# A change to a kernel

A Trainium2 kernel in raw Bass. Each change is traced through the code before it is run; then its result is given, and at the end why.

## The inputs

From the reference program:

~~~python
kernel_name = 'mk_prb_d1_jaxref_r4_c44b06'
~~~

The reference program's inputs, by name, type and shape:

~~~text
L0_attn_x: float32 [2, 2048, 256]
L0_attn_W_Q: float32 [16, 64, 256]
L0_attn_b_Q: float32 [16, 64]
L0_attn_W_K: float32 [16, 64, 256]
L0_attn_b_K: float32 [16, 64]
L0_attn_W_V: float32 [16, 64, 256]
L0_attn_b_V: float32 [16, 64]
L0_attn_W_O: float32 [16, 256, 64]
L0_attn_b_O: float32 [256]
L0_ffn_router_weight: float32 [32, 256]
L0_ffn_e_score_correction_bias: float32 [32]
L0_ffn_gate_up_proj: float32 [32, 256, 256]
L0_ffn_down_proj: float32 [32, 256, 128]
L0_ffn_shared_gate: float32 [512, 256]
L0_ffn_shared_up: float32 [512, 256]
L0_ffn_shared_down: float32 [256, 512]
~~~

## The kernel

This version passes the check below. Parts that the changes do not touch are left out, as marked.

~~~python
from contextlib import ExitStack
import concourse.bass as bass
from concourse import mybir
F32 = mybir.dt.float32
F32R = mybir.dt.float32r
BF16 = mybir.dt.bfloat16
U32 = mybir.dt.uint32
ALU = mybir.AluOpType
ACT = mybir.ActivationFunctionType
AX = mybir.AxisListType
P = 128
B, T, D = 2, 2048, 256
# ... lines 13 to 15 left out
H, DH = 16, 64
E, K = 32, 8
I, SI = 128, 512
CAP = 512
LIMIT, SCALE, EPS = 7.0, 2.5, 1e-5
CH = 512
# ... lines 22 to 24 left out
SLOTS = E * CAP
def wait_pos(eng, sem, value):
    if not isinstance(value, int) or value > 0:
        eng.wait_ge(sem, value)
def wait_apart(eng, sem, value, passed):
    if isinstance(value, int):
        wait_pos(eng, sem, value)
    else:
        eng.wait_ge(sem, value)
        eng.sem_inc(passed, 1)
class Memory:
    def __init__(self, nc, stack, tag):
        self.nc, self.stack, self.tag = nc, stack, tag
    def sb(self, name, shape, dt=F32):
        return self.stack.enter_context(self.nc.sbuf_tensor(f"{self.tag}_{name}", shape, dt))
    def ps(self, name, shape, dt=F32):
        return self.stack.enter_context(self.nc.psum_tensor(f"{self.tag}_{name}", shape, dt))
    def sem(self, name):
        return self.stack.enter_context(self.nc.semaphore(f"{self.tag}_{name}"))
    def sems(self, name, n):
        return [self.sem(f"{name}{i}") for i in range(n)]
def project_and_route(nc, io, scr, keep, ahead):
    with ExitStack() as stack:
        m = Memory(nc, stack, "pr")
        ps = m.ps("ps", [P, 8, CH])
# ... lines 50 to 79 left out
        earlier = m.sb("earlier", [P, P], BF16)
# ... lines 81 to 130 left out
        sp_waits, pool_waits = m.sem("sp_waits"), m.sem("pool_waits")
        block = stack.enter_context(nc.Block())
        XG = NT // 4
# ... lines 134 to 142 left out
        def _(sp):
# ... lines 144 to 162 left out
            sp.dma_start(scr["ye"][SLOTS:SLOTS + P, :], zeros[:, 0:D]).then_inc(zero_stored, 16)
            def store_qk(c):
                for n, u, is_key, pair in qk_units(c):
                    dst = scr["k"].rearrange("(x a) t -> a x t", a=2) if is_key else scr["q"]
                    wait_apart(sp, qk_lo, n + 1, sp_waits)
# ... lines 168 to 176 left out
            with sp.Fori(0, NC) as c:
                wait_apart(sp, base_done, c + 1, sp_waits)
                sp.dma_start(scr["base"][:, bass.ds(c * TPC, TPC), :], base[:, :, :]).then_inc(base_stored, 16)
            with sp.Fori(ROUTED, NC) as c:
                store_qk(c)
            for t in range(NT):
                for half in range(2):
                    n = 2 * t + half
                    wait_apart(sp, v_summed, n + 1, sp_waits)
# ... lines 186 to 188 left out
            for q in range(2):
                sp.wait_ge(scattered[q], NT // 2 * K * 16)
            for e in range(2):
                load_expert(sp, io, scr, ahead, e, e)
            for n in range(4):
                sp.wait_ge(qk_stored[n], NC * H // 4 * 32)
# ... lines 195 to 199 left out
        def _(pool):
            ident = keep["ident"]
# ... lines 202 to 212 left out
            for g in range(4):
                tiles = slice(g * XG, (g + 1) * XG)
                wait_apart(pool, moments_done, g + 1, pool_waits)
                nc.gpsimd.tensor_scalar(veps[:, tiles], moments[:, tiles, 1], EPS, None, ALU.add
                                        ).then_inc(pool_step, 1)
                wait_apart(pool, pool_step, g + 2, pool_waits)
# ... lines 219 to 227 left out
            def scatter(i):
                for q in range(2):
                    wait_apart(pool, scattered[q], i * (K * 16), pool_waits)
                    nc.gpsimd.tensor_copy(stage_i[:, q, :], keep["index"][:, bass.ds(2 * i + q, 1), :]
                                          .rearrange("p a k -> p (a k)"))
                    nc.gpsimd.tensor_copy(stage_x[:, q, :], xn[:, bass.ds(2 * i + q, 1), :]
                                          .rearrange("p a d -> p (a d)")).then_inc(staged, 1)
                    wait_apart(pool, staged, 2 * i + q + 1, pool_waits)
                    for k in range(K):
                        nc.gpsimd.indirect_dma_start(
                            out=scr["xbuf"][:, :],
                            out_offset=bass.IndirectOffsetOnAxis(ap=stage_i[:, q, k:k + 1], axis=0),
                            in_=stage_x[:, q, :], in_offset=None,
                            bounds_check=SLOTS - 1, oob_is_err=False).then_inc(scattered[q], 16)
# ... lines 242 to 244 left out
            for q in range(2):
                pool.wait_ge(scattered[q], NT // 2 * K * 16)
        @block.scalar
        def _(act):
# ... lines 249 to 253 left out
            for c in range(NC):
                for n in (2 * c, 2 * c + 1):
                    act.wait_ge(xt_ready, n + 1)
                    nc.scalar.copy(xnT[:, n % 2, c * CH:(c + 1) * CH], ps[:, n % 4, :]).then_inc(xnT_done, 1)
# ... lines 258 to 260 left out
            for half in range(2):
                act.wait_ge(scores_turned, (half + 1) * NC // 2)
                nc.scalar.copy(score[:, half * 16:half * 16 + 16, :],
                               ps[:, 4 + half, :].rearrange("p (t e) -> p t e", e=E)).then_inc(score_done, 1)
# ... lines 265 to 285 left out
        def _(dve):
            nc.vector.memset(zeros, 0.0).then_inc(zero_made, 1)
            for g in range(4):
                tiles = range(g * XG, (g + 1) * XG)
# ... lines 290 to 352 left out
            rows = ta[:, 0:K, :].rearrange("p k e -> p (k e)")
            flat = top[:, :, :].rearrange("p t k -> p (t k)")
            link(nc.vector.tensor_scalar(rows, flat, 0.0, float(SLOTS + 1), ALU.is_equal, ALU.mult))
            nc.vector.scalar_tensor_tensor(out=keep["index"][:, :, :].rearrange("p t k -> p (t k)"), in0=rows,
                                           scalar=-1.0, in1=flat, op0=ALU.add, op1=ALU.add
                                           ).then_inc(index_done, 1)
# ... lines 359 to 364 left out
            def shared(c):
                for u in range(4):
# ... lines 367 to 369 left out
                    nc.vector.tensor_tensor(hid[:, u, :], silu_g[:, u % 2, :], ps[:, 2 * (u % 2) + 1, :],
                                            ALU.mult).then_inc(hid_done, 1)
# ... lines 372 to 381 left out
            dve.wait_ge(qk_lo, ROUTED * H)
# ... lines 383 to 389 left out
            for u in range(4):
                dve.wait_ge(qk_stored[u], NC * H // 4 * 32)
            for n in range(2 * NT):
                dve.wait_ge(v_ready, n + 1)
                wait_pos(dve, v_stored[n % 4], (n // 4) * 16)
                nc.vector.tensor_tensor(v_rows[:, n % 4, :], ps[:, n % 4, :],
                                        bv[:, (n % 2) * 512:(n % 2 + 1) * 512], ALU.add).then_inc(v_summed, 1)
        @block.tensor
        def _(pe):
# ... lines 399 to 431 left out
            def counts():
                pe.wait_ge(mask_done, 1)
                for h in range(2):
                    nc.tensor.matmul(ps[:, h, :], earlier[:, :], maskb[:, h * 512:(h + 1) * 512],
                                     start=True, stop=True)
                    last = nc.tensor.matmul(ps[:, 2 + h, :], onesb[:, :], maskb[:, h * 512:(h + 1) * 512],
# ... lines 438 to 441 left out
            def qk(c):
                for n, u, is_key, pair in qk_units(c):
                    w = wk if is_key else wq
                    wait_pos(pe, qk_lo, n - 3)
                    for k in range(DK):
                        last = nc.tensor.matmul(ps[:, 4 + u % 4, :], w[:, k, pair * P:(pair + 1) * P],
                                                xnT[:, k, bass.ds(c * CH, CH)],
                                                start=(k == 0), stop=(k == DK - 1))
                    last.then_inc(qk_ready, 1)
                    if isinstance(c, int) and n == COUNTS_AT:
                        counts()
            def gate_up(c, u):
                wait_pos(pe, hid_done, c * 4 + u - 1)
                for bank, w in ((2 * (u % 2), wg), (2 * (u % 2) + 1, wu)):
                    for k in range(DK):
                        last = nc.tensor.matmul(ps[:, bank, :], w[:, k, u * P:(u + 1) * P],
                                                xnT[:, k, bass.ds(c * CH, CH)],
                                                start=(k == 0), stop=(k == DK - 1))
                last.then_inc(gu_ready, 1)
            def shared(c, following):
                for u in range(1, 4):
                    gate_up(c, u)
                if following:
# ... lines 465 to 467 left out
                for j in range(TPC):
                    for u in range(4):
                        last = nc.tensor.matmul(ps[:, 4 + j // 2, (j % 2) * D:(j % 2 + 1) * D],
# ... lines 471 to 477 left out
            pe.wait_ge(qk_lo, ROUTED * H)
            shared(0, True)
            with pe.Fori(1, NC - 1) as c:
# ... lines 481 to 483 left out
            with pe.Fori(ROUTED, NC) as c:
                qk(c)
            for n in range(2 * NT):
                t, half = n // 2, n % 2
                wait_pos(pe, v_summed, n - 3)
                for k in range(DK):
                    last = nc.tensor.matmul(ps[:, n % 4, :], xnT[:, k, t * P:(t + 1) * P],
                                            wv[:, k, half * 512:(half + 1) * 512],
                                            start=(k == 0), stop=(k == DK - 1))
                last.then_inc(v_ready, 1)
def load_expert(sp, io, scr, ahead, e, q):
    sp.dma_start(ahead["xe"][:, q, :, :], scr["xbuf"][bass.ds(e * CAP, CAP), :]
                 .rearrange("(t p) d -> p t d", p=P)).then_inc(ahead["loaded"][q], 16)
    sp.dma_start(ahead["gu"][:, q, :, :], io["gu"][bass.ds(e, 1), :, :, :]
                 .rearrange("a p k o -> p (a k) o")).then_inc(ahead["loaded"][q], 16)
    sp.dma_start(ahead["dn"][:, q, :], io["dn"][bass.ds(e, 1), :, :]
                 .rearrange("a p d -> p (a d)")).then_inc(ahead["loaded"][q], 16)
def run_experts(nc, io, scr, keep, ahead, start):
    with ExitStack() as stack:
        m = Memory(nc, stack, "ex")
        ps = m.ps("ps", [P, 8, CH])
        CT = CAP // P
        xe, gu, dn, loaded = (ahead[name] for name in ("xe", "gu", "dn", "loaded"))
# ... lines 507 to 510 left out
        hid = m.sb("hid", [P, 2, CAP])
        dn_old = m.sb("dn_old", [P, 2, D])
        ye = m.sb("ye", [P, 2, CT, D])
        turned = m.sem("turned")
        xeT_done = m.sem("xeT_done")
        gu_ready = m.sem("gu_ready")
        gate_done = m.sem("gate_done")
        up_done = m.sem("up_done")
        silu_done = m.sem("silu_done")
        hid_done = m.sem("hid_done")
        dn_kept = m.sem("dn_kept")
        down_ready = m.sem("down_ready")
        ye_done = m.sem("ye_done")
        stored = m.sems("stored", 2)
        sp_waits, pool_waits = m.sem("sp_waits"), m.sem("pool_waits")
        block = stack.enter_context(nc.Block())
        @block.sync
        def _(sp):
            def load(i):
                for q in range(2):
                    e = 2 * i + q
                    wait_apart(sp, turned, 2 * i + q - 1, sp_waits)
# ... lines 533 to 539 stand in the diff
        @block.gpsimd
        def _(pool):
            def store(i):
                for q in range(2):
                    e = 2 * i + q
                    wait_apart(pool, ye_done, 2 * i + q + 1, pool_waits)
                    pool.dma_start(scr["ye"][bass.ds(e * CAP, CAP), :].rearrange("(t p) d -> p t d", p=P),
                                   ye[:, q, :, :]).then_inc(stored[q], 16)
            with pool.Fori(0, E // 2) as i:
                store(i)
            for q in range(2):
                pool.wait_ge(stored[q], E // 2 * 16)
        @block.scalar
        def _(act):
            def turn(i, q):
                n = 2 * i + q
                act.wait_ge(turned, n + 1)
                nc.scalar.copy(xeT[:, q, :, :], ps[:, 0:2, :]).then_inc(xeT_done, 1)
            def down(i, q):
                n = 2 * i + q
                act.wait_ge(down_ready, n + 1)
                wait_pos(act, stored[q], i * 16)
                nc.scalar.copy(ye[:, q, :, :].rearrange("p t d -> p (t d)"),
                               ps[:, 2:4, :].rearrange("p b c -> p (b c)")).then_inc(ye_done, 1)
# ... lines 564 to 567 left out
            for q in range(2):
                turn(0, q)
                silu(0, q)
            def both(i):
                for q in range(2):
                    turn(i, q)
# ... lines 574 to 576 left out
            with act.Fori(2, E // 2) as i:
# ... lines 578 to 581 left out
        def _(dve):
            def hidden(i):
                for q in range(2):
# ... lines 585 to 588 left out
                    nc.vector.tensor_scalar(gate[:, q, :], ps[:, 4 + 2 * q, :], LIMIT, None, ALU.min
                                            ).then_inc(gate_done, 1)
                    nc.vector.tensor_scalar(up[:, q, :], ps[:, 5 + 2 * q, :], LIMIT, -LIMIT, ALU.min, ALU.max
# ... lines 592 to 594 left out
                    nc.vector.tensor_tensor(hid[:, q, :], silu_g[:, q, :], up[:, q, :], ALU.mult
                                            ).then_inc(hid_done, 1)
            hidden(0)
            with dve.Fori(1, E // 2) as i:
                hidden(i)
        @block.tensor
        def _(pe):
            def turn(i, q):
                pe.wait_ge(loaded[q], i * 48 + 48)
                wait_pos(pe, xeT_done, 2 * i + q)
                for k in range(DK):
                    for t in range(CT):
                        last = nc.tensor.transpose(ps[:, k, t * P:(t + 1) * P],
                                                   xe[:, q, t, k * P:(k + 1) * P], keep["ident"][:, :])
                last.then_inc(turned, 1)
            def gate_up(i, q):
# ... lines 611 to 613 left out
                for side in range(2):
                    for k in range(DK):
                        last = nc.tensor.matmul(ps[:, 4 + 2 * q + side, :], gu[:, q, k, side * I:(side + 1) * I],
                                                xeT[:, q, k, :], start=(k == 0), stop=(k == DK - 1))
                last.then_inc(gu_ready, 1)
            def down(i, q):
                n = 2 * i + q
                pe.wait_ge(hid_done, n + 1)
                pe.wait_ge(dn_kept, n + 1)
                wait_pos(pe, ye_done, n)
                for t in range(CT):
                    last = nc.tensor.matmul(ps[:, 2 + t // 2, (t % 2) * D:(t % 2 + 1) * D],
                                            hid[:, q, t * P:(t + 1) * P], dn_old[:, q, :], start=True, stop=True)
                last.then_inc(down_ready, 1)
            for q in range(2):
                turn(0, q)
                gate_up(0, q)
            def both(i):
                for q in range(2):
                    turn(i, q)
                    down(i - 1, q)
                    gate_up(i, q)
            both(1)
            with pe.Fori(2, E // 2) as i:
                both(i)
            for q in range(2):
                down(E // 2 - 1, q)
GT = 4
# ... lines 642 to 666 stand in the diff
        m = Memory(nc, stack, "at")
        ps = m.ps("ps", [P, 8, CH])
        q_hh, q_ll, k_hl, q_loaded, k_loaded = (start[name] for name in ("q_hh", "q_ll", "k_hl",
# ... lines 670 to 676 stand in the diff
        turned_sb = m.sb("turned_sb", [P, 2, TURNED, QD, GT, 32])
        acc = m.sb("acc", [P, TILES, D])
        half_max = m.sb("half_max", [P, 2, 2])
        neg_max = m.sb("neg_max", [P, 2])
        half_sum = m.sb("half_sum", [P, TILES, 2])
        total = m.sb("total", [P, TILES])
        inv = m.sb("inv", [P, TILES])
        g_index = m.sb("g_index", [P, K], U32)
# ... lines 685 to 691 stand in the diff
        late_scored = m.sem("late_scored")
        max_step = m.sem("max_step")
        max_done = m.sem("max_done")
        early_exp = m.sem("early_exp")
        late_exp = m.sem("late_exp")
        blocks_done = m.sem("blocks_done")
        exchanged = m.sems("exchanged", 2)
        diag_done = m.sem("diag_done")
        turned = m.sem("turned")
        copied = m.sem("copied")
        pv_done = m.sem("pv_done")
        oT_done = m.sem("oT_done")
        sum_step = m.sem("sum_step")
        inv_done = m.sem("inv_done")
        projected = m.sem("projected")
        scaled = m.sem("scaled")
        added = m.sem("added")
        base_loaded = m.sems("base_loaded", 4)
        first_stored = m.sems("first_stored", 4)
        out_stored = m.sem("out_stored")
        g_staged = m.sem("g_staged")
        gathered = m.sems("gathered", 2)
        g_scaled = m.sem("g_scaled")
        g_added = m.sem("g_added")
# ... lines 716 to 722 stand in the diff
                back = [(s - 1) // GT, (s - PV_LAG) // GT, (s - OUT_LAG) // GT]
# ... lines 724 to 756 stand in the diff
        def _(sp):
            def next_q(b, h, g):
# ... lines 759 to 768 stand in the diff
                sp.dma_start(v[:, first:end, :],
# ... lines 770 to 776 stand in the diff
                group = (b * H + h) * GROUPS + g
                wait_apart(sp, pv_done, GT * (group - 1), sp_waits)
# ... lines 779 to 819 stand in the diff
        @block.gpsimd
        def _(pool):
            def row(k):
                return rows_first[:, k, :] if k < K // 2 else rows_last[:, k - K // 2, :]
            def load_base(b, t):
# ... lines 825 to 910 stand in the diff
                    banks, done = LATE, late_scored
                for u, bank in enumerate(range(*banks)):
                    c = 2 * half + u
                    for q, first in ((q_hh, True), (q_ll, False)):
                        last = nc.tensor.matmul(ps[:, bank, :], q[:, g % 2, j * P:(j + 1) * P],
                                                k_hl[:, side, c * CH:(c + 1) * CH],
# ... lines 917 to 986 stand in the diff
                nc.scalar.activation(prob[:, i % 2, half * 1024:(half + 1) * 1024],
                                     ps[:, banks[0]:banks[1], :].rearrange("p b c -> p (b c)"),
# ... lines 989 to 1024 stand in the diff
            def maximum(s, half):
                i, tile = s["s"], s["tile"]
                dve.wait_ge(late_scored if half else early_scored, tile + 1)
                banks = LATE if half else EARLY[i % 2]
                nc.vector.tensor_reduce(half_max[:, i % 2, half:half + 1], ps[:, banks[0]:banks[1], :],
                                        AX.XY, ALU.max).then_inc(max_step, 1)
                if half == 1:
                    dve.wait_ge(max_step, 2 * tile + 2)
                    wait_pos(dve, early_exp, tile - 1)
                    nc.vector.tensor_scalar(neg_max[:, i % 2:i % 2 + 1], half_max[:, i % 2, 0:1],
                                            half_max[:, i % 2, 1:2], -(DH ** -0.5), ALU.max, ALU.mult
                                            ).then_inc(max_done, 1)
            def turn_blocks(s):
                group, parity, j = s["turn"]
                g = (s["s"] - 1) // GT % GROUPS
                back = 1 if s["s"] == 0 else 0
                dve.wait_ge(early_exp, s["tile"])
                if j == 0:
                    wait_pos(dve, exchanged[parity], exchanges(s["head"] - back, g) - QD * (QD - 1) * 16)
                    wait_pos(dve, diag_done, QD * (group - 1))
                nc.vector.transpose(blocks[:, parity, :, j, :, :].rearrange("p c t k -> p t c k"),
                                    prob[:, (s["s"] - 1) % 2, 0:MOVED * P].rearrange("p (t c k) -> p t c k", c=QD, k=32)
                                    ).then_inc(blocks_done, 1)
            def body(b, h, s):
                if s["scores"]:
                    maximum(s, 0)
                    maximum(s, 1)
                if s["turn"]:
                    turn_blocks(s)
                if s["pv"] and s["pv"][2] == 0:
                    group, g, _ = s["pv"]
                    tiles = slice(g * GT, (g + 1) * GT)
                    dve.wait_ge(early_exp, GT * (group + 1))
                    nc.vector.tensor_tensor(total[:, tiles], half_sum[:, tiles, 0], half_sum[:, tiles, 1], ALU.add
                                            ).then_inc(sum_step, 1)
                    dve.wait_ge(sum_step, group + 1)
                    nc.vector.reciprocal(inv[:, tiles], total[:, tiles]).then_inc(inv_done, 1)
            over_heads(dve, body)
def build(nc, io):
    scr = {
        "xbuf": nc.dram_tensor("xbuf", (SLOTS, D), F32, kind="Internal").ap(),
        "ye": nc.dram_tensor("ye", (SLOTS + P, D), F32, kind="Internal").ap(),
        "q": nc.dram_tensor("q_parts", (2, H * DH, TOK), F32, kind="Internal").ap(),
        "k": nc.dram_tensor("k_parts", (H * P, TOK), F32, kind="Internal").ap(),
        "v": nc.dram_tensor("v_rows", (H, P, NT, DH), F32, kind="Internal").ap(),
        "base": nc.dram_tensor("base", (P, NT, D), F32, kind="Internal").ap(),
    }
    with ExitStack() as stack:
        m = Memory(nc, stack, "keep")
        keep = {
            "ident": m.sb("ident", [P, P]),
            "index": m.sb("index", [P, NT, K], U32),
            "gain": m.sb("gain", [P, NT, K]),
        }
        with ExitStack() as across:
            n = Memory(nc, across, "ahead")
            ahead = {
                "xe": n.sb("xe", [P, 2, CAP // P, D]),
                "gu": n.sb("gu", [P, 2, DK, 2 * I]),
                "dn": n.sb("dn", [P, 2, D]),
                "loaded": n.sems("loaded", 2),
            }
            project_and_route(nc, io, scr, keep, ahead)
            start = {
                "q_hh": n.sb("q_hh", [P, 2, CH], F32R),
                "q_ll": n.sb("q_ll", [P, 2, CH], F32R),
                "k_hl": n.sb("k_hl", [P, 2, T], F32R),
                "q_loaded": n.sems("q_loaded", 2),
                "k_loaded": n.sems("k_loaded", 2),
            }
            run_experts(nc, io, scr, keep, ahead, start)
            attend(nc, io, scr, keep, ahead, start)
def kernel(**inputs):
# ... lines 1098 to 1101 left out
    def halves(w):
        return w.T.reshape(DK, P, -1).transpose(1, 0, 2)
    wo = a["L0_attn_W_O"].transpose(0, 2, 1)
    gu = a["L0_ffn_gate_up_proj"].transpose(0, 2, 1).reshape(E, DK, P, 2 * I)
    laid = {
        "x": a["L0_attn_x"].reshape(TOK, D),
        "wq": halves(a["L0_attn_W_Q"].reshape(H * DH, D)),
        "wk": halves(a["L0_attn_W_K"].reshape(H * DH, D)),
        "wv": halves(a["L0_attn_W_V"].reshape(H * DH, D)),
        "bq": a["L0_attn_b_Q"].reshape(H // 2, P).T,
        "bk": a["L0_attn_b_K"].reshape(H // 2, P).T,
        "bv": a["L0_attn_b_V"].reshape(H * DH),
        "bo": a["L0_attn_b_O"],
        "wo": np.concatenate([wo, wo], axis=1),
# ... lines 1116 to 1133 left out
~~~

## The check

Each version is built for the chip and then run in the instruction-level simulator with its race detector on. The run must end, and the outputs must be finite and agree with the reference within bounds. A version can fail by a data race, a semaphore race, a deadlock, NaN or inf, wrong values, a read of memory that it has not written, or a refusal by the build. The simulator fills memory that was never written with NaN and refuses most reads of bytes that still belong to an earlier tile.

## Change 1, to the kernel above

~~~diff
--- before.py
+++ after.py
@@ -533,7 +533,8 @@
                     wait_apart(sp, gu_ready, 2 * i + q - 1, sp_waits)
                     wait_apart(sp, dn_kept, 2 * i + q - 1, sp_waits)
                     load_expert(sp, io, scr, ahead, e, q)
-            load_k(sp, scr, start, 0, 0, 0)
+            for part in range(2):
+                load_k(sp, scr, start, 0, 0, 0, part)
             load_q(sp, scr, start, 0, 0, 0)
             with sp.Fori(1, E // 2) as i:
                 load(i)
@@ -642,25 +643,26 @@
 TILES = T // P
 GROUPS = TILES // GT
 QD = P // 32
-MOVED = 13
+MOVED = 14
 TURNED = NS - MOVED
 PV_LAG = 2 * GT
 OUT_LAG = 3 * GT + 1
-LAST = OUT_LAG + TILES - 1
-GQ = GT // 2
-PV_PLACES = ((13, 16), (0, 5), (5, 9), (9, 13))
+LAST = OUT_LAG + TILES
+PV_PLACES = ((14, 16), (0, 5), (5, 10), (10, 14))
+FETCHED, ADDED = 3, (8, 11, 12, 15)
 ACROSS = (0, 2, 1, 3)
 EARLY = ((0, 2), (4, 6))
 LATE = (2, 4)
-PV_BANK = 6
-UPPER = ((2, 0), (3, 1), (2, 1), (3, 0), (2, 3), (3, 2))
+PV_BANK, TURN_BANK = 6, 7
 def load_q(sp, scr, start, b, h, g):
     for part, dst in ((0, start["q_hh"]), (1, start["q_ll"])):
         src = scr["q"][part, bass.ds(h * DH, DH), b * T + g * CH:b * T + (g + 1) * CH]
         sp.dma_start(dst[:, g % 2, :].bitcast(F32), src.unsqueeze(1).to_broadcast([DH, 2, CH])
                      ).then_inc(start["q_loaded"][g % 2], 16)
-def load_k(sp, scr, start, b, h, side):
-    sp.dma_start(start["k_hl"][:, side, :].bitcast(F32), scr["k"][bass.ds(h * P, P), b * T:(b + 1) * T]
+def load_k(sp, scr, start, b, h, side, part):
+    keys = slice(part * T // 2, (part + 1) * T // 2)
+    sp.dma_start(start["k_hl"][:, side, keys].bitcast(F32),
+                 scr["k"][bass.ds(h * P, P), b * T + part * T // 2:b * T + (part + 1) * T // 2]
                  ).then_inc(start["k_loaded"][side], 16)
 def attend(nc, io, scr, keep, ahead, start):
     with ExitStack() as stack:
@@ -670,7 +672,7 @@
                                                                          "q_loaded", "k_loaded"))
         v = m.sb("v", [P, NS, DH])
         wo = ahead["dn"]
-        oT = ahead["xe"][:, 0, :, :].rearrange("p t d -> p (t d)").rearrange("p (g c) -> p g c", c=CH)[:, :, 0:GQ * P]
+        oT = ahead["xe"][:, 0, :, :].rearrange("p t d -> p (t d)").rearrange("p (g c) -> p g c", c=CH)
         prob = m.sb("prob", [P, 2, T])
         blocks = m.sb("blocks", [P, 2, QD, GT, MOVED, 32])
         moved = m.sb("moved", [P, 2, QD, GT, MOVED, 32])
@@ -685,7 +687,7 @@
         g_gain = m.sb("g_gain", [P, K])
         rows_first = ahead["gu"][:, :, :, :].rearrange("p q k o -> p (q k) o")
         rows_last = ahead["xe"][:, 1, :, :]
-        scaled_sb = m.sb("scaled", [P, GT, D])
+        scaled_sb = m.sb("scaled", [P, 2, D])
         v_loaded = m.sems("v_loaded", GT)
         wo_loaded = m.sems("wo_loaded", 2)
         early_scored = m.sem("early_scored")
@@ -716,7 +718,10 @@
         sp_waits, pool_waits = m.sem("sp_waits"), m.sem("pool_waits")
         block = stack.enter_context(nc.Block())
         def slots(b, h):
+            i, u = h if isinstance(h, tuple) else (0, h)
+            h = 2 * i + u
             head = b * H + h
+            pair, side = b * (H // 2) + i + u // 2, u % 2
             opens = b == 0 and isinstance(h, int) and h == 0
             for s in range(LAST if b == B - 1 and isinstance(h, int) and h == H - 1 else TILES):
                 tile = head * TILES + s
@@ -724,33 +729,27 @@
                 turn = not opens or s >= 1
                 pv = not opens or s >= PV_LAG
                 out = not opens or s >= OUT_LAG
-                place = (s - OUT_LAG) % GT
                 yield dict(
-                    s=s, head=head, tile=tile, scores=s < TILES,
-                    send=(head * GROUPS + (s - 5) // GT, (s - 5) // GT % 2, (s - 5) % GT)
-                    if (not opens or s >= 5) and s < TILES + 5 and (s - 5) % GT < 3 else None,
-                    diag=(head * GROUPS + (s - 6) // GT, (s - 6) // GT % 2, (s - 6) % GT)
-                    if (not opens or s >= 6) and s < TILES + 6 and s % 2 == 0 else None,
+                    s=s, h=h, head=head, tile=tile, scores=s < TILES, side=side, pair=pair,
+                    out_side=1 - side if s < OUT_LAG else side, out_pair=pair - 1 if s < OUT_LAG and not side else pair,
+                    diag=(head * GROUPS + (s - 5) // GT, (s - 5) // GT % 2, (s - 5) % GT)
+                    if (not opens or s >= 5) and s < TILES + 5 and (s - 5) % GT < 2 else None,
                     turn=(head * GROUPS + back[0], back[0] % 2, (s - 1) % GT) if turn and s <= TILES else None,
-                    taken=(head * GROUPS + (s - 2) // GT, (s - 2) // GT % 2, (s - 2) % GT)
-                    if s % 2 == 0 and (not opens or s >= 2) and s <= TILES else None, taken_all=head * TILES // 2 + s // 2,
+                    late=(not opens or s >= 2) and s <= TILES + 1,
                     pv=(head * GROUPS + back[1], back[1] % GROUPS, (s - PV_LAG) % GT)
                     if pv and s < PV_LAG + TILES else None,
-                    pv_group=head * GROUPS + back[2] + 1, projected=head * TILES + back[2] * GT + (0, GQ, GQ, GT)[place],
-                    out=[(head * TILES + back[2] * GT + place + half, back[2] % GROUPS, place // 2 + half * GQ, half,
-                          s < OUT_LAG) for half in range(2)]
-                    if out and place % 2 == 0 and s < OUT_LAG + TILES else ())
+                    out=(head * GROUPS + back[2], back[2] % GROUPS, (s - OUT_LAG) % GT, s < OUT_LAG)
+                    if out and s < OUT_LAG + TILES else None)
         def over_heads(eng, body):
             for b in range(B):
                 for s in slots(b, 0):
                     body(b, 0, s)
-                with eng.Fori(1, H - 1) as h:
-                    for s in slots(b, h):
-                        body(b, h, s)
+                with nc.Fori(0, H // 2 - 1, engines=[eng.engine], hint_back_edge=True) as i:
+                    for u in (1, 2):
+                        for s in slots(b, (i, u)):
+                            body(b, (i, u), s)
                 for s in slots(b, H - 1):
                     body(b, H - 1, s)
-        def out_of(s, half):
-            return ps[:, EARLY[(s["s"] + 1) % 2][0] + half, 0:D]
         def exchanges(head, g):
             return (head * (GROUPS // 2) + g // 2 + 1) * (QD * (QD - 1) * 16)
         @block.sync
@@ -759,10 +758,9 @@
                 group = (b * H + h) * GROUPS + g
                 wait_apart(sp, late_scored, GT * (group - 1), sp_waits)
                 load_q(sp, scr, start, b, h, g)
-            def next_k(b, h, side):
-                head = b * H + h
-                wait_apart(sp, late_scored, (head - 1) * TILES + (side + 1) * TILES // 2, sp_waits)
-                load_k(sp, scr, start, b, h, side)
+            def next_k(b, h, side, part):
+                wait_apart(sp, late_scored, (b * H + h - 1) * TILES, sp_waits)
+                load_k(sp, scr, start, b, h, side, part)
             def load_v(b, h, place):
                 wait_apart(sp, pv_done, GT * ((b * H + h) * GROUPS - 1) + place + 1, sp_waits)
                 first, end = PV_PLACES[place]
@@ -770,7 +768,7 @@
                              scr["v"][bass.ds(h, 1), :, b * NS + first:b * NS + end, :]
                              .rearrange("a p t c -> p (a t) c")).then_inc(v_loaded[place], 16)
             def load_wo(b, h, side):
-                wait_apart(sp, projected, (b * H + h) * TILES - TILES // 2 * (1 - side), sp_waits)
+                wait_apart(sp, projected, (b * H + h - 1) * TILES + 1, sp_waits)
                 sp.dma_start(wo[:, side, :], io["wo"][bass.ds(h, 1), :, :].rearrange("a p d -> p (a d)")
                              ).then_inc(wo_loaded[side], 16)
             def exchange(b, h, g):
@@ -779,41 +777,38 @@
                 wait_apart(sp, blocks_done, GT * (group + 1), sp_waits)
                 for turn in range(1, QD):
                     for r, c in zip(ACROSS, ACROSS[turn:] + ACROSS[:turn]):
-                        if r >= QD // 2:
-                            continue
                         sp.dma_start(moved[c * 32:(c + 1) * 32, g % 2, r, :, :, :],
                                      blocks[r * 32:(r + 1) * 32, g % 2, c, :, :, :]
                                      ).then_inc(exchanged[g % 2], 16)
             def store_out(b):
-                for n in range(TILES):
-                    t = n // GT * GT + (0, 2, 1, 3)[n % GT]
-                    sp.wait_ge(added, ((b + 1) * H - 1) * TILES + n + 1)
+                for t in range(TILES):
+                    sp.wait_ge(added, ((b + 1) * H - 1) * TILES + t + 1)
                     sp.dma_start(io["out"][(b * TILES + t) * P:(b * TILES + t + 1) * P, :], acc[:, t, :]
                                  ).then_inc(out_stored, 16)
-            def head_loads(b, h, before, following):
+            def head_loads(b, h, side, before, following):
                 next_q(b, h, 1)
-                next_k(b, h, 1)
                 if before is not None:
                     exchange(*before, GROUPS - 1)
                 next_q(b, h, 2)
                 load_v(b, h, 0)
                 exchange(b, h, 0)
-                load_wo(b, h, 0)
+                load_wo(b, h, side)
                 for place in range(1, GT):
                     load_v(b, h, place)
                 next_q(b, h, 3)
                 if following is not None:
-                    next_k(*following, 0)
+                    next_k(*following, 1 - side, 0)
                 exchange(b, h, 1)
                 if following is not None:
                     next_q(*following, 0)
+                    next_k(*following, 1 - side, 1)
                 exchange(b, h, 2)
-                load_wo(b, h, 1)
             for b in range(B):
-                head_loads(b, 0, (b - 1, H - 1) if b else None, (b, 1))
-                with sp.Fori(1, H - 1) as h:
-                    head_loads(b, h, (b, h - 1), (b, h + 1))
-                head_loads(b, H - 1, (b, H - 2), (b + 1, 0) if b + 1 < B else None)
+                head_loads(b, 0, 0, (b - 1, H - 1) if b else None, (b, 1))
+                with sp.Fori(0, H // 2 - 1) as i:
+                    for u in (1, 2):
+                        head_loads(b, 2 * i + u, u % 2, (b, 2 * i + u - 1), (b, 2 * i + u + 1))
+                head_loads(b, H - 1, 1, (b, H - 2), (b + 1, 0) if b + 1 < B else None)
             exchange(B - 1, H - 1, GROUPS - 1)
             store_out(B - 1)
             sp.wait_ge(out_stored, TILES * 16)
@@ -825,86 +820,86 @@
                 pool.dma_start(acc[:, t, :], scr["base"][:, b * TILES + t, :]).then_inc(base_loaded[t % 4], 16)
             def store_first(t):
                 pool.dma_start(io["out"][t * P:(t + 1) * P, :], acc[:, t, :]).then_inc(first_stored[t % 4], 16)
-            def routed(b, h, s):
-                n = s["head"]
-                if s["s"] % 2:
-                    return
-                if s["s"] == 0:
+            def fetch(b, s):
+                h, n, half = s["h"], s["head"], s["s"] // GT
+                if half == 0:
                     tile = b * TILES + h
                     nc.gpsimd.tensor_copy(g_index[:, :], keep["index"][:, bass.ds(tile, 1), :]
                                           .rearrange("p a k -> p (a k)"))
                     nc.gpsimd.tensor_copy(g_gain[:, :], keep["gain"][:, bass.ds(tile, 1), :]
                                           .rearrange("p a k -> p (a k)")).then_inc(g_staged, 1)
                     wait_apart(pool, g_staged, n + 1, pool_waits)
+                if not isinstance(n, int) or n > 0 or half:
+                    group = n * GROUPS + half - 1
+                    wait_apart(pool, diag_done, QD * (group + 1), pool_waits)
+                for k in range(half * K // 2, (half + 1) * K // 2):
+                    nc.gpsimd.indirect_dma_start(
+                        out=row(k), out_offset=None, in_=scr["ye"][:, :],
+                        in_offset=bass.IndirectOffsetOnAxis(ap=g_index[:, k:k + 1], axis=0),
+                        bounds_check=SLOTS, oob_is_err=True).then_inc(gathered[half], 16)
+            def routed(b, s, first):
+                h, n = s["h"], s["head"]
                 into = acc[:, bass.ds(h, 1), :].rearrange("p a d -> p (a d)")
-                for k in (s["s"] % K, s["s"] % K + 1):
-                    if s["s"] < K:
-                        nc.gpsimd.indirect_dma_start(
-                            out=row(k), out_offset=None, in_=scr["ye"][:, :],
-                            in_offset=bass.IndirectOffsetOnAxis(ap=g_index[:, k:k + 1], axis=0),
-                            bounds_check=SLOTS, oob_is_err=True).then_inc(gathered[k // (K // 2)], 16)
-                    else:
-                        nc.gpsimd.tensor_scalar(row(k), row(k), g_gain[:, k:k + 1], None, ALU.mult
-                                                ).then_inc(g_scaled, 1)
-                        wait_apart(pool, g_scaled, n * K + k + 1, pool_waits)
-                        nc.gpsimd.tensor_tensor(into, into, row(k), ALU.add).then_inc(g_added, 1)
-                        wait_apart(pool, g_added, n * K + k + 1, pool_waits)
-            def diagonal(group, parity, r):
+                for k in (first, first + 1):
+                    nc.gpsimd.tensor_scalar(row(k), row(k), g_gain[:, k:k + 1], None, ALU.mult).then_inc(g_scaled, 1)
+                    wait_apart(pool, g_scaled, n * K + k + 1, pool_waits)
+                    nc.gpsimd.tensor_tensor(into, into, row(k), ALU.add).then_inc(g_added, 1)
+                    wait_apart(pool, g_added, n * K + k + 1, pool_waits)
+            def diagonal(n, group, parity, half):
                 wait_apart(pool, blocks_done, GT * (group + 1), pool_waits)
                 wait_apart(pool, pv_done, GT * (group - 1), pool_waits)
-                for q in (r, r + 1):
-                    nc.gpsimd.tensor_copy(moved[q * 32:(q + 1) * 32, parity, q, :, :, :],
-                                          blocks[q * 32:(q + 1) * 32, parity, q, :, :, :]).then_inc(diag_done, 1)
-                    wait_apart(pool, diag_done, QD * group + q + 1, pool_waits)
+                for r in (2 * half, 2 * half + 1):
+                    nc.gpsimd.tensor_copy(moved[r * 32:(r + 1) * 32, parity, r, :, :, :],
+                                          blocks[r * 32:(r + 1) * 32, parity, r, :, :, :]).then_inc(diag_done, 1)
             def body(b, h, s):
                 i = s["s"]
-                first, last = isinstance(h, int) and h == 0, isinstance(h, int) and h == H - 1
-                if i % 2 == 0 and 0 < i <= K:
-                    part = (i - 1) // (K // 2)
-                    wait_apart(pool, gathered[part], s["head"] * 64 + 16 * (i - part * (K // 2)), pool_waits)
-                if s["diag"]:
-                    diagonal(*s["diag"])
-                if i == 0 and not first and not last:
+                if i == 0 and isinstance(h, tuple) and h[1] == 1:
                     for q in range(4):
                         pool.wait_ge(base_loaded[q], 64 * (b + 1))
-                if b == 1 and first and i % GT == 1:
-                    g = i // GT
-                    for t in range(g * GT, (g + 1) * GT):
+                if s["out"]:
+                    group, g, j, behind = s["out"]
+                    n, t = group * GT + j, g * GT + j
+                    if h == 0 and not behind:
+                        pool.wait_ge(base_loaded[t % 4], 64 * b + 16 * (t // 4 + 1))
+                    wait_apart(pool, scaled, n + 1, pool_waits)
+                    nc.gpsimd.tensor_tensor(acc[:, t, :], acc[:, t, :], scaled_sb[:, t % 2, :], ALU.add
+                                            ).then_inc(added, 1)
+                    wait_apart(pool, added, n + 1, pool_waits)
+                    if b == 0 and h == H - 1 and not behind or b == 1 and h == 0 and behind:
+                        store_first(t)
+                        if t >= 2:
+                            pool.wait_ge(first_stored[(t - 2) % 4], 16 * ((t - 2) // 4 + 1))
+                            load_base(1, t - 2)
+                if b == 1 and h == 0 and i == OUT_LAG:
+                    for t in range(TILES - 2, TILES):
                         pool.wait_ge(first_stored[t % 4], 16 * (t // 4 + 1))
                         load_base(1, t)
-                for n, g, j, half, behind in s["out"]:
-                    t = g * GT + j
-                    if first and not behind:
-                        pool.wait_ge(base_loaded[t % 4], 64 * b + 16 * (t // 4 + 1))
-                    wait_apart(pool, scaled, n + 1, pool_waits)
-                    nc.gpsimd.tensor_tensor(acc[:, t, :], acc[:, t, :], scaled_sb[:, j, :], ALU.add
-                                            ).then_inc(added, 1)
-                    wait_apart(pool, added, n + 1, pool_waits)
-                    if b == 0 and last and not behind or b == 1 and first and behind:
-                        store_first(t)
-                if b == 0 and first and i < TILES // 2:
+                if b == 0 and h == 0 and i < TILES // 2:
                     for t in (2 * i, 2 * i + 1):
                         load_base(0, t)
-                if first and i == K:
+                if h == 0 and i == K:
                     pool.wait_ge(base_loaded[0], 64 * b + 16)
-                if i < TILES:
-                    routed(b, h, s)
+                if i in (FETCHED + 2, FETCHED + GT + 2):
+                    part = i // GT - 1
+                    wait_apart(pool, gathered[part], s["head"] * 64 + 64, pool_waits)
+                if s["diag"]:
+                    diagonal(s["head"], *s["diag"])
+                if i in (FETCHED, FETCHED + GT):
+                    fetch(b, s)
+                if i in ADDED:
+                    routed(b, s, 2 * ADDED.index(i))
             over_heads(pool, body)
         @block.tensor
         def _(pe):
             def score(s, half):
                 i, head, tile = s["s"], s["head"], s["tile"]
-                g, j, side = i // GT, i % GT, i // (TILES // 2)
+                g, j, side = i // GT, i % GT, s["side"]
                 if half == 0:
                     if j == 0:
                         pe.wait_ge(q_loaded[g % 2], 32 * (head * 2 + g // 2) + 32)
-                    if i % (TILES // 2) == 0:
-                        pe.wait_ge(k_loaded[side], 16 * head + 16)
+                    if i == 0:
+                        pe.wait_ge(k_loaded[side], 32 * s["pair"] + 32)
                     wait_pos(pe, early_exp, tile - 1)
-                    if i % 2:
-                        wait_pos(pe, copied, s["taken_all"])
-                    else:
-                        wait_pos(pe, scaled, s["projected"])
                     banks, done = EARLY[i % 2], early_scored
                 else:
                     wait_pos(pe, late_exp, tile)
@@ -917,70 +912,73 @@
                                                 start=first, stop=not first)
                 last.then_inc(done, 1)
             def transpose(s):
-                pe.wait_ge(late_exp, s["tile"])
-                pe.wait_ge(early_exp, s["tile"])
-                for a in range(2):
-                    for j in range(TURNED):
-                        t = MOVED + j
-                        last = nc.tensor.transpose(ps[:, EARLY[1][0] + a, j * P:(j + 1) * P],
-                                                   prob[:, a, t * P:(t + 1) * P], keep["ident"][:, :])
+                tile = s["tile"] - 2
+                pe.wait_ge(late_exp, tile + 1)
+                wait_pos(pe, copied, tile)
+                if s["out"]:
+                    wait_pos(pe, scaled, s["out"][0] * GT + s["out"][2])
+                for j in range(TURNED):
+                    t = MOVED + j
+                    last = nc.tensor.transpose(ps[:, TURN_BANK, j * P:(j + 1) * P],
+                                               prob[:, s["s"] % 2, t * P:(t + 1) * P], keep["ident"][:, :])
                 last.then_inc(turned, 1)
             def times_v(s):
                 group, g, place = s["pv"]
                 parity = g % 2
                 tiles = range(*PV_PLACES[place])
                 if place == 0:
-                    pe.wait_ge(copied, GT // 2 * (group + 1))
+                    pe.wait_ge(copied, GT * (group + 1))
                     wait_pos(pe, oT_done, group)
                 else:
                     pe.wait_ge(diag_done, QD * (group + 1))
                     pe.wait_ge(exchanged[parity], exchanges(s["head"] - (1 if s["s"] < PV_LAG else 0), g))
                 pe.wait_ge(v_loaded[place], 16 * (s["head"] + (1 if s["s"] >= PV_LAG else 0)))
                 for t in tiles:
-                    for half in range(2):
-                        side, queries = half * DH, slice(half * GQ, (half + 1) * GQ)
-                        p_T = (moved[:, parity, :, queries, t, :] if t < MOVED else
-                               turned_sb[:, parity, t - MOVED, :, queries, :])
-                        last = nc.tensor.matmul(ps[side:side + DH, PV_BANK, 0:GQ * P], v[:, t, :], p_T,
-                                                start=(place == 0 and t == tiles[0]),
-                                                stop=(place == GT - 1 and t == tiles[-1]))
+                    side = t % 2 * DH
+                    p_T = moved[:, parity, :, :, t, :] if t < MOVED else turned_sb[:, parity, t - MOVED, :, :, :]
+                    last = nc.tensor.matmul(ps[side:side + DH, PV_BANK, :], v[:, t, :], p_T,
+                                            start=(place == 0 and t < tiles[0] + 2),
+                                            stop=(place == GT - 1 and t >= tiles[-1] - 1))
                 last.then_inc(pv_done, 1)
             def project(s):
-                for n, g, j, half, behind in s["out"]:
-                    if j == 0:
-                        pe.wait_ge(oT_done, s["pv_group"])
-                        pe.wait_ge(wo_loaded[g // 2], 16 * (s["head"] + (0 if behind else 1)))
-                    if half == 0:
-                        pe.wait_ge(early_exp, min(s["s"], TILES) + s["head"] * TILES)
-                        wait_pos(pe, scaled, n)
-                    rows, queries = slice(half * DH, (half + 1) * DH), slice(j % GQ * P, (j % GQ + 1) * P)
-                    nc.tensor.matmul(out_of(s, half), oT[rows, g % 2, queries], wo[rows, g // 2, :],
-                                     start=True, stop=True).then_inc(projected, 1)
+                group, g, j, behind = s["out"]
+                n = group * GT + j
+                if j == 0:
+                    pe.wait_ge(oT_done, group + 1)
+                    pe.wait_ge(wo_loaded[s["out_side"]], 16 * s["out_pair"] + 16)
+                wait_pos(pe, scaled, n)
+                if s["late"]:
+                    pe.wait_ge(copied, s["tile"] - 1)
+                for side in (0, DH):
+                    last = nc.tensor.matmul(ps[side:side + DH, TURN_BANK, 0:D],
+                                            oT[:, g % 2, j * P + side:j * P + side + DH], wo[:, s["out_side"], :],
+                                            start=True, stop=True)
+                last.then_inc(projected, 1)
             def body(b, h, s):
+                if s["late"]:
+                    transpose(s)
                 if s["scores"]:
                     score(s, 0)
                     score(s, 1)
-                project(s)
-                if s["taken"]:
-                    transpose(s)
+                if s["out"]:
+                    project(s)
                 if s["pv"]:
                     times_v(s)
             over_heads(pe, body)
         @block.scalar
         def _(act):
             def take(s):
-                group, parity, j = s["taken"]
-                act.wait_ge(turned, s["taken_all"])
+                group, parity, j = s["turn"]
+                act.wait_ge(turned, s["tile"])
                 wait_pos(act, pv_done, GT * (group - 2) + 1)
-                nc.scalar.copy(turned_sb[:, parity, :, :, j:j + 2, :].rearrange("p t r a c -> p (t r) a c"),
-                               ps[:, EARLY[1][0]:EARLY[1][1], 0:TURNED * P].rearrange("p a (t c) -> p t a c", c=32)
-                               ).then_inc(copied, 1)
+                nc.scalar.copy(turned_sb[:, parity, :, :, j, :],
+                               ps[:, TURN_BANK, 0:TURNED * P].rearrange("p (t r c) -> p t r c", r=QD, c=32)).then_inc(copied, 1)
             def exponent(s, half):
                 i, tile = s["s"], s["tile"]
                 wait_pos(act, blocks_done, tile - 1)
                 if half == 1:
                     act.wait_ge(max_done, tile + 1)
-                    wait_pos(act, turned, s["taken_all"])
+                    wait_pos(act, turned, tile - 1)
                     banks, done = LATE, late_exp
                 else:
                     banks, done = EARLY[i % 2], early_exp
@@ -989,36 +987,30 @@
                                      ACT.Exp, bias=neg_max[:, i % 2:i % 2 + 1], scale=DH ** -0.5,
                                      accum_out=half_sum[:, i % TILES, half:half + 1]).then_inc(done, 1)
             def scale_out(s):
-                for n, g, j, half, _ in s["out"]:
-                    act.wait_ge(projected, n + 1)
-                    if j == 0:
-                        act.wait_ge(inv_done, s["pv_group"])
-                    wait_pos(act, added, n - GT + 1)
-                    t = g * GT + j
-                    nc.scalar.activation(scaled_sb[:, j, :], out_of(s, half), ACT.Identity, scale=inv[:, t:t + 1]
-                                         ).then_inc(scaled, 1)
-            def send_upper(group, parity, part):
-                act.wait_ge(blocks_done, GT * (group + 1))
-                wait_pos(act, pv_done, GT * (group - 1))
-                for r, c in UPPER[2 * part:2 * part + 2]:
-                    nc.scalar.dma_start(moved[c * 32:(c + 1) * 32, parity, r, :, :, :],
-                                        blocks[r * 32:(r + 1) * 32, parity, c, :, :, :]).then_inc(exchanged[parity], 16)
+                group, g, j, _ = s["out"]
+                n, t = group * GT + j, g * GT + j
+                act.wait_ge(projected, n + 1)
+                if j == 0:
+                    act.wait_ge(inv_done, group + 1)
+                wait_pos(act, added, n - 1)
+                nc.scalar.activation(scaled_sb[:, t % 2, :], ps[:, TURN_BANK, 0:D], ACT.Identity,
+                                     scale=inv[:, t:t + 1]).then_inc(scaled, 1)
             def body(b, h, s):
-                scale_out(s)
-                if s["taken"]:
+                if s["out"]:
+                    scale_out(s)
+                if s["scores"]:
+                    exponent(s, 1)
+                if s["turn"]:
                     take(s)
                 if s["scores"]:
-                    exponent(s, 1)
                     exponent(s, 0)
                 if s["pv"] and s["pv"][2] == GT - 1:
                     group, g, _ = s["pv"]
                     act.wait_ge(pv_done, GT * (group + 1))
                     wait_pos(act, projected, GT * (group - 1))
                     nc.scalar.copy(oT[:, g % 2, :].rearrange("p (j r c) -> p r j c", r=QD, c=32),
-                                   ps[:, PV_BANK, 0:GQ * P].rearrange("p (r j c) -> p r j c", j=GQ, c=32)
+                                   ps[:, PV_BANK, :].rearrange("p (r j c) -> p r j c", j=GT, c=32)
                                    ).then_inc(oT_done, 1)
-                if s["send"]:
-                    send_upper(*s["send"])
             over_heads(act, body)
         @block.vector
         def _(dve):
~~~

### Trace

1. Hunks in order.
- `run_experts`: `load_k` in two parts, 32 on `k_loaded[0]`.
- Constants: `MOVED` 14, `TURNED` 2 (16 key tiles), `LAST` 29, new `PV_PLACES`, `FETCHED`, `ADDED`, `TURN_BANK` 7; `load_k` moves half the keys.
- `oT` becomes [P,2,512]; `scaled_sb` [P,2,D].
- `slots`: `side`, `pair`, `out_side`, `out_pair`, `late`, one `out` per slot; `over_heads` runs two heads per `nc.Fori` trip.
- Sync: `k_hl` and `wo` alternate by head; all 12 exchanges issue here.
- Pool: `fetch`/`routed` split, `diagonal` loses its self-wait, batch-1 base loads move.
- PE: transposes and projection in bank 7; `times_v` splits keys over partition halves of bank 6; `score` loses `copied`/`scaled` waits.
- ACT: new order, `send_upper` removed.

2. SBUF in bytes per partition: keep 2560, ahead 14336, start 24576, `v` 4096, `prob` 16384, `blocks` and `moved` 57344 each, `turned_sb` 8192, `acc` 16384, small tiles about 350, `scaled` 2048. Total about 203600 against about 212990 usable. It fits.

3. `k_loaded`. Head 0: pair 0, side 0, wait 32. Head 1 (i=0,u=1): pair 0, side 1, 32. Head 2 (u=2): pair 1, side 0, 64. Head 15 as int: (0,15), pair 7, side 1, 256. Each wait is a full count of both parts. Can a load overwrite keys in use? `next_k` waits `late_scored >= (head-1)*16`, by which the head two back, the last reader of that side, has finished.

4. `wo_loaded`. Head n reads `wo[side]` from its slot 13 to slot 12 of head n+1. With `s < 13` and side 0, `out_side` 1 and `pair-1` name the previous head; with side 1, the same pair. `load_wo` for head n+2 waits `projected >= (n+1)*16+1`, past the last read and past the waits at j == 0.

5. Bank 7. Banks 0-1, 4-5 are `EARLY`, 2-3 `LATE`, 6 PV, so the waits dropped from `score` guarded sharing that has gone. PE slot s transposes tile-2 after `copied >= tile-2` and `scaled >= n`. ACT `take` in slot s-1 waits `turned >= tile-1`, the count that transpose produces. `project` waits `copied >= tile-1`; `scale_out` waits `projected >= n+1`. Slot 2 of head 0 gives `turned` 1, met by `take` in slot 1. Slot 14: `scaled >= 1`. Tail: slot 17 transposes tile 15 for `take` in slot 16; slots 18 to 28 rely on `wait_pos(pe, scaled, n)`. PE and ACT strictly alternate.

6. A cycle? `take(s)` needs PE slot s finished. That slot needs `late_exp >= tile` and `copied >= tile-1` (ACT slot s-1), `oT_done` (group g made in slot 11+4g, used in 12+4g and 13+4g), `diag_done` (pool slots 5+4g, 6+4g, used from 9+4g) and `exchanged`. `scale_out(s)` needs `project(s)` and `added >= n-1` from pool slot s-2. DVE `turn_blocks(s)` needs `early_exp >= tile`, which follows PE's first act in slot s. On sync the waits fall at slots 0, 3, 4, 4, 5-7, 7, 8, 11, 12, each ahead of its consumer (q group 2 at 8, exchange 0 at 9, q group 3 at 12, exchange 1 at 13). Every wait points backwards.

7. `exchanged`: 3 turns × 4 DMAs × 16 = 192, equal to `QD*(QD-1)*16`. The two waits of `send_upper` (`blocks_done`, `pv_done`) stand at the head of `exchange`.

8. `prob` and `turned_sb`. The transposes read columns 1792:2048 of `prob[:, s % 2]` after `late_exp >= tile+1`. `exponent(s,1)` overwrites them after `turned >= tile-1` and `blocks_done >= tile-1`. `take` writes [P,2,4,32] from a source of that shape, after `pv_done >= 4(group-2)+1`; place 0 (tiles 14, 15) is the only reader.

9. `times_v`. t=14 starts partitions 0-63, t=15 starts 64-127; t=12, 13 stop. The Trainium skill, "PSUM — Partial Sum Buffer", states that a first matmul clears bits only on the quadrants it writes, so the two groups are independent. 512 fp32 columns fill one bank. Even key tiles sum below, odd above; `project` contracts all 128 partitions against `np.concatenate([wo, wo], axis=1)`, which adds the halves. `(r j c)` to `(j r c)` with j=4 puts query tile j at `j*P`; each 64-column slice lands on partitions `side:side+64`, matching `inv`. The `oT` copy waits `projected >= 4(group-1)`. `oT` occupies `xe[:,0]`, apart from `rows_last`.

10. `diag_done` without its self-wait. Slots 5, 6 give rows 0-3; all waits are multiples of 4. Could group g+1's increments fill group g's count? The four copies write disjoint partitions. Between groups the pool waits on a later instruction of its own (`added`, `g_added`) or on `diag_done` in `fetch`. The Trainium skill, "GPSIMD Engine Reference", warns that consecutive Pool instructions are no barrier, but each core takes its shares in turn and completion needs all eight, so that later completion covers the earlier copies.

11. Gathers. Slot 3 fetches rows 0-3, waited in slot 5 (part 0, 64n+64), used in 8 and 11. Slot 7 fetches rows 4-7, waited in 9, used in 12 and 15. `g_index` is rewritten in slot 3, after the previous head's slot-9 wait. `g_scaled` and `g_added` run n*8+k+1 in order. `fetch` waits `diag_done` only for copies already issued, and skips n=0, half 0.

12. Base loads. In slot 8 of batch 0, `base_loaded[0] >= 16` has four DMAs on one semaphore: can another meet it? The Trainium skill, "DMA: Bandwidth & Descriptors", warns of this, and states that on the software path all 16 engines post an increment that lands after that engine's earlier writes. The full `gathered[0]` count in slot 5 therefore covers tiles 0-7, and `gathered[1]` in slot 9 covers all 16 before slot 13. Batch 1: `store_first` t=0-2 in slots 13-15, t=3-15 in slots 0-12; each `load_base(1, t-2)` follows a full `first_stored` count with one store outstanding. Tile 0 precedes the slot-3 gathers, so the wait for 80 in slot 8 is covered; slot 13 loads 14, 15; head 1 waits 128 on all four. `acc[15]` gets its routed rows before its store in slot 12.

13. `nc.Fori(..., engines=[eng.engine], hint_back_edge=True)`: the Trainium skill does not say whether the builder takes this form. Register-valued waits are non-negative from head 1.

14. Weighing. No certain fault appears in the printed lines. The riskiest new access is PE's reuse of bank 7, closed by `pe.wait_ge(copied, s["tile"] - 1)` and the `scaled` wait in `transpose`. Residual risk lies in the partial `base_loaded` waits and the loop form. The version should pass.

Verdict before the run: it passes the check (chance of passing: 72 in 100).

### Result

The version failed with a data race.

~~~text
RaceCondition: Serialization hazard (Pool instruction with Q7 core 0 reading SBUF partitions 32-47 then Pool instruction with Q7 core 2 reading SBUF partitions 32-47): the earlier instruction is Pool instruction #440 and engine Pool is only synchronized with Pool instructions through #438 when the current instruction issues; two Q7 cores both reading, or both writing, the same 16 SBUF partitions at the same time can corrupt data and hang the Pool engine (seen on trn2 hardware). Make the Pool engine wait for the earlier instruction's completion before it issues the current one.
Earlier instruction:
I-4200 :  PL TensorCopy out=[dt.float32@at_moved_set+467712:[[14336, 32], [1, 1792]]] in=[dt.float32@at_blocks_set+467712:[[14336, 32], [1, 1792]]]  update:S[at_diag_done]++1
Current instruction:
I-4204 :  PL TensorScalarPtr out=[dt.float32@ahead_gu_set+512:[[1024, 128], [1, 256]]] in=[dt.float32@ahead_gu_set+512:[[1024, 128], [1, 256]], dt.float32@at_g_gain_set+2:[[8, 128], [1, 1]]] op0=AluOpType.mult reverse0=False op1=AluOpType.bypass reverse1=False apply_transpose=False is_tensor_scalar_addr=False is_scalar_tensor_tensor=False is_tensor_tensor_scan=False negate_second_output=False  update:S[at_g_scaled]++1
~~~

## Trying a fix

The earlier instruction, #440, is `diagonal`'s copy: 467712 = 32*14336 + 5*1792, hence partitions 32-63, parity 1, `r` 1, with Q7 core 0 on 32-47. The current one scales row 2 (offset 512) in slot 11, with core 2 on 32-47. Slots 9 and 10 copy group 1; no Pool wait covers those copies before `routed`. Change 1 set this off by dropping the `wait_apart` on `diag_done` after each copy. Step 10 relied on a later instruction's completion, but that instruction is itself the conflicting one. `added` instructions in slots 2, 6 and 14 can likewise follow uncovered copies. A repair must complete each pair before any full-height Pool instruction; waiting at the end of `diagonal` covers every such place. Within a pair no partitions are shared, so one wait suffices.

~~~diff
--- before.py
+++ after.py
@@ -852,4 +852,5 @@
                     nc.gpsimd.tensor_copy(moved[r * 32:(r + 1) * 32, parity, r, :, :, :],
                                           blocks[r * 32:(r + 1) * 32, parity, r, :, :, :]).then_inc(diag_done, 1)
+                wait_apart(pool, diag_done, QD * group + 2 * half + 2, pool_waits)
             def body(b, h, s):
                 i = s["s"]
~~~

The wait asks for 2 or 4 copies of the current group, both already issued, so Pool cannot block on later work. Slot 11 then starts after #440 has completed, and the additions in slots 2, 6 and 14 are covered too. Group counts stay multiples of 4 for other engines. It adds one semaphore wait per pair and no space. The remaining risk is a fault hidden behind this early stop, such as in bank 7 or the base loads. Chance of passing: 83 in 100.

The patched version passed the check.

The run confirms that a wait after each pair of copies clears the race, and no second fault shows in the simulator; no run on a chip is shown. The patch cures the fault. It gives up the overlap between a pair and later Pool work, also between slots 9 and 10 of head 0, where none of the copies conflict. The `diag_done` wait in `fetch` is now redundant and could go.

## Why change 1 failed

The rule is the one in the message: two Q7 cores must not read, or write, the same 16 partitions at once. Cores are counted from the operand's start partition, so a copy that starts at partition 32 and an instruction over all 128 partitions assign partitions 32-47 to different cores.

Before the change, `wait_apart(pool, diag_done, QD * group + q + 1, pool_waits)` after every copy kept the two apart.

On trn2 such an overlap has been seen to corrupt data and hang the engine, as the message says; whether the cores meet depends on timing.

The trace in hindsight. Step 10 examined the removed wait but asked only whether one group's increments could fill another's count. It answered with "The four copies write disjoint partitions" and "Between groups the pool waits on a later instruction of its own". A wait of that kind comes after the later instruction has issued, so it cannot separate that instruction from the copies. The step cited the warning that consecutive Pool instructions are no barrier, then argued only that a later completion covers the earlier copies. It did not ask whether a later instruction could put another core on a copy's partitions while the copy still ran.

Listing Pool's instructions for slots 9 to 11 of head 0 shows four 32-partition copies, then a 128-partition `tensor_scalar`, with no `diag_done` wait between them. From head 1 on, the `acc` add of the slot after each `diagonal` call, such as slots 6 and 10, follows the copies in the same way: the only Pool waits on `diag_done` left are those in `fetch`, in slots 3 and 7, and in slots 3 and 7 `body` places the add ahead of them.

Step 14's "No certain fault appears in the printed lines" was therefore false. The bank 7 reuse that it called riskiest, the partial `base_loaded` waits and the `nc.Fori` form stand unchanged in the patched version, which passed. The counts of steps 2, 5 and 11 hold on recount.

To carry over. When a change removes or moves a wait between Pool compute instructions, list the Pool instructions around it slot by slot and count each operand's cores from its own start partition. Where two different cores would both read, or both write, the same 16 partitions, check that Pool waits for the earlier instruction's completion before it issues the later one, even when the tensors are unrelated.
